# A change to a kernel

A Trainium2 kernel in raw Bass for eight cores. Each change is traced through the code before it is run; then its result is given, and at the end why.

## The inputs

From the reference program:

~~~python
kernel_name = 'mk_prb_d1_jaxref_1024_8ed6ed'
def setup_inputs(seed: int = 0):
    np.random.seed(seed)
    _w = jnp.asarray
    def _L0_attn_setup():
        import jax, jax.numpy as jnp
        import numpy as np
        N_HEADS = 16
        D_MODEL = 1024
        SEQ_LEN = 2048
        BATCH = 4
        key = jax.random.key(seed)
        k1, k2, k3 = jax.random.split(key, 3)
        std = 1.0 / np.sqrt(D_MODEL)
        x = jax.random.normal(k1, (BATCH, SEQ_LEN, D_MODEL), dtype=jnp.float32)
        w_qkv = std * jax.random.normal(k2, (D_MODEL, 3 * D_MODEL), dtype=jnp.float32)
        w_o = std * jax.random.normal(k3, (D_MODEL, D_MODEL), dtype=jnp.float32)
        return {'x': x, 'w_qkv': w_qkv, 'w_o': w_o}
    _L0_attn_in = _L0_attn_setup()
    def _L0_ffn_setup():
        import jax, jax.numpy as jnp
        import numpy as np
        B, T, D, F, E = (2, 1024, 1024, 4096, 8)
        EPS = 1e-06
        key = jax.random.key(seed)
        k = jax.random.split(key, 5)
        scale = 0.02
        return {'x': jax.random.normal(k[0], (B, T, D), dtype=jnp.float32), 'rms_w': jnp.ones((D,), dtype=jnp.float32), 'gate_w': jax.random.normal(k[1], (E, D), dtype=jnp.float32) * scale, 'W1': jax.random.normal(k[2], (E, D, F), dtype=jnp.float32) * scale, 'b1': jnp.zeros((E, F), dtype=jnp.float32), 'W2': jax.random.normal(k[3], (E, F, D), dtype=jnp.float32) * scale, 'b2': jnp.zeros((E, D), dtype=jnp.float32)}
    _L0_ffn_in = _L0_ffn_setup()
    _d = {
        "L0_attn_x": _L0_attn_in["x"],
        "L0_attn_w_qkv": _L0_attn_in["w_qkv"],
        "L0_attn_w_o": _L0_attn_in["w_o"],
        "L0_ffn_rms_w": _L0_ffn_in["rms_w"],
        "L0_ffn_gate_w": _L0_ffn_in["gate_w"],
        "L0_ffn_W1": _L0_ffn_in["W1"],
        "L0_ffn_b1": _L0_ffn_in["b1"],
        "L0_ffn_W2": _L0_ffn_in["W2"],
        "L0_ffn_b2": _L0_ffn_in["b2"],
    }
    _x0 = _d["L0_attn_x"]
    _d["L0_attn_x"] = jax.random.normal(jax.random.fold_in(jax.random.key(seed), 1), (2, 8192, 1024), dtype=_x0.dtype)
    del _x0
    return _d
~~~

## The kernel

This version passes the check below. Parts that the changes do not touch are left out, as marked.

~~~python
import numpy as np
import ml_dtypes
import concourse.bass as bass
import concourse.mybir as mybir
from concourse.bass import IndirectOffsetOnAxis
from concourse.bass_utils import run_bass_kernel_spmd
from contextlib import ExitStack
F32 = mybir.dt.float32
BF16 = mybir.dt.bfloat16
I32 = mybir.dt.int32
AF = mybir.ActivationFunctionType
ALU = mybir.AluOpType
AX = mybir.AxisListType
B, S, D = 2, 8192, 1024
H = 16
FF, NE = 4096, 8
TOWN, NCH = 2048, 16
NG = 16
NPAIR = 8
NB = 23
SC = 1.0 / 32.0
EPS_LN, EPS_RMS = 1e-5, 1e-6
NXR = 6
NXN = 4
NR = 3
NPT = 5
LAG = 3
VS = 66
RTF_J, RTF_B, RTF_P, RTF_E = 0, 128, 128 + 8 * NB, 128 + 8 * NB + 4
RTF_N = RTF_E + 128
ROUTE_STEPS = 13
NC0 = 2
class Unit:
    def __init__(self, p, t, kbs, c0):
        self.p, self.t, self.kbs, self.c0 = p, t, kbs, c0
        self.w = 128 * (4 - c0)
        self.diag = kbs[0] >= 16 * t
        self.first = kbs[0] == 0
        self.last = kbs[-1] == 16 * t + 15
# ... lines 40 to 52 left out
class Slot:
    def __init__(self, u, pv):
        self.u, self.pv, self.items = u, pv, []
class Plan:
    def __init__(self):
        self.units = U = _units()
        n = len(U)
        self.per = per = n // NPAIR
        self.slots = [Slot(None, None) for _ in range(4)]
# ... lines 62 to 66 left out
        u0 = 4
        tend = [u0 + u for u in range(n) if U[u].last]
        def spread(s0, s1, items):
            m = s1 - s0
            for i, it in enumerate(items):
                self.slots[s0 + i * m // len(items)].items.append(it)
        def pieces(p, g):
            return ([("K", p, g, a) for a in range(4)] + [("Q", p, g, 0)]
                    + [("V", p, g, a) for a in range(4)])
# ... lines 76 to 107 left out
        for s in tend[3:-1]:
            a_, b_ = self.slots[s + LAG + 1], self.slots[s + LAG + 2]
            mv = [it for it in b_.items if it[0] in ("K", "Q", "V")]
            b_.items = [it for it in b_.items if it not in mv]
            a_.items += mv
        busy = {s + LAG + k for s in tend for k in (0, 1, 2)}
        g0 = u0 + per + 2
        for ch in range(NCH):
            b = g0 + 15 * ch
            self.slots[b].items.append(("gload", ch))
            free = [s for s in range(b + 5, b + 20) if s not in busy]
            for k in range(4):
                self.slots[free[k]].items.append(("gdve", ch, k))
            self.slots[free[4]].items.append(("Y", 0, ch, 0))
            self.slots[free[4]].items.append(("gst", ch))
            self.slots[free[6]].items.append(("Y", 1, ch, 0))
# ... lines 124 to 131 left out
        self.slots[free[2]].items.append(("gexp",))
        for k in range(ROUTE_STEPS):
            self.slots[free[4 + k]].items.append(("tail",))
        b = free[4 + ROUTE_STEPS] - 20
        for ch in range(NCH):
            self.slots[b + 24 + 4 * ch].items.append(("xload", ch))
        self.last_of = last_of = {"K": 3, "Q": 0, "V": 3, "T": 0, "G": 0, "R": 0, "X": 0, "Y": 0}
        self.bank, self.prev, self.fin = {}, {}, {}
        holder, running, lastbank, end_slot = [None, None], set(), 1, {}
        for si, sl in enumerate(self.slots):
            for it in sl.items:
                if it[0] not in last_of:
                    continue
# ... lines 145 to 152 left out
                    lastbank = k
                    running.add(jb)
                if it[3] == last_of[it[0]]:
                    running.discard(jb)
                    self.fin[jb] = len(self.fin)
                    end_slot[jb] = si
        self.use_last = {}
        for jb in self.fin:
            if jb[0] in ("K", "Q", "V"):
                n_ = self.use(jb[1], jb[2])
                if n_ not in self.use_last or self.fin[jb] > self.fin[self.use_last[n_]]:
                    self.use_last[n_] = jb
        stored = max(i for i, sl in enumerate(self.slots) if ("store", NG - 1) in sl.items)
        for n_ in range(NG, NG * (NPAIR - 1)):
# ... lines 167 to 174 left out
    def use(self, p, g):
        return g if p < 2 else 16 * (p - 1) + g
class Waits:
    def __init__(self, eng):
        self.eng, self.seen = eng, {}
    def wait_ge(self, sem, n):
        if n > self.seen.get(sem.name, 0):
            self.seen[sem.name] = n
            self.eng.wait_ge(sem, n)
def _build():
    nc = bass.Bass("TRN2", target_bir_lowering=False)
    DT = nc.dram_tensor
# ... lines 187 to 192 left out
    w1q = DT("w1q", [NE * 4 * 128, 8 * 1024], F32, kind="ExternalInput").ap()
    w2q = DT("w2q", [NE * 4 * 128, 8 * 1024], F32, kind="ExternalInput").ap()
# ... lines 195 to 200 left out
    NSLOT = NB * 128
# ... lines 202 to 206 left out
    w2qb = DT("w2qb", [NE * 128, 8 * 1024], BF16, kind="Internal").ap()
    w1qb = DT("w1qb", [NE * 4 * 128, 8 * 1024], BF16, kind="Internal").ap()
    P = Plan()
    U = P.units
    def own_rows(ap, ch):
        return ap[512 * ch:512 * ch + 128, :]
    ctx = ExitStack()
    E = ctx.enter_context
    OT = E(nc.sbuf_tensor("OT", [128, NPAIR * TOWN], BF16))
    slot_i = E(nc.sbuf_tensor("msloti", [128, NCH], I32))
    wi32 = E(nc.sbuf_tensor("mwi32", [128, 4 * NB], I32))
    w20i = E(nc.sbuf_tensor("mw20i", [128, NB], I32))
    b1i32 = E(nc.sbuf_tensor("mb1i32", [128, NB], I32))
    b2i32 = E(nc.sbuf_tensor("mb2i32", [128, NB], I32))
    sc16 = E(nc.sbuf_tensor("msc16", [128, NCH], F32))
    pool = E(nc.sbuf_tensor("pool", [128, 53504], BF16))
    cut = [0]
    def carve(n):
        cut[0] += n
        return pool[:, cut[0] - n:cut[0]]
    KT0, VP0 = carve(S), carve(64 * 2 * VS)
    XT = [carve(8 * 512) for i in range(NR)]
    XR = [carve(2 * D).bitcast(F32) for i in range(NXR)]
    XN = [carve(D) for i in range(NXN)]
    WP = [carve(8 * 384) for i in range(2)]
    QT0 = carve(TOWN)
    W1S = [pool[:, q * 8192:(q + 1) * 8192] for q in range(4)]
    W2S = [pool[:, (4 + q) * 8192:(5 + q) * 8192] for q in range(2)]
    YSV = [pool[:, 49152 + i * 2 * D:49152 + (i + 1) * 2 * D].bitcast(F32) for i in range(2)]
    sem = nc.alloc_semaphore
    s_gw1 = [sem(f"s_gw1_{q}") for q in range(4)]
    s_gw2 = [sem(f"s_gw2_{q}") for q in range(4)]
    s_xsc = [sem(f"s_xscatter{i}") for i in range(4)]
    s_cast = sem("s_weight_cast")
    s_cast2 = sem("s_second_layer_cast")
    with ExitStack() as actx:
        Ea = actx.enter_context
        KT = [KT0, Ea(nc.sbuf_tensor("akt1", [128, S], BF16))[:]]
        VP = [VP0, Ea(nc.sbuf_tensor("avp1", [128, 64 * 2 * VS], BF16))[:]]
        QT = [QT0, Ea(nc.sbuf_tensor("aqt1", [128, TOWN], BF16))[:]]
        PT = [Ea(nc.sbuf_tensor(f"apt{i}", [128, 1024], BF16)) for i in range(NPT)]
        OB = [Ea(nc.sbuf_tensor(f"aob{i}", [128, 512], BF16)) for i in range(2)]
        rmsb = Ea(nc.sbuf_tensor("arms", [128, D], F32))
        cap = Ea(nc.sbuf_tensor("acap", [128, 4 * 128], BF16))
        idb = Ea(nc.sbuf_tensor("aid", [128, 128], BF16))
        rtc = Ea(nc.sbuf_tensor("artc", [128, 256], BF16))
        rtf = Ea(nc.sbuf_tensor("artf", [128, RTF_N], F32))
        gf = Ea(nc.sbuf_tensor("agf", [128, 8 * NE], F32))
        ghi = Ea(nc.sbuf_tensor("aghi", [128, 8 * NE], BF16))
        glo = Ea(nc.sbuf_tensor("aglo", [128, 8 * NE], BF16))
        eps5 = Ea(nc.sbuf_tensor("aeps5", [128, 1], F32))
        eps6 = Ea(nc.sbuf_tensor("aeps6", [128, 1], F32))
        bst = [Ea(nc.sbuf_tensor(f"abst{i}", [128, 48], F32)) for i in range(2)]
        mv = Ea(nc.sbuf_tensor("amv", [128, 128], F32))
        lnv = Ea(nc.sbuf_tensor("alnv", [128, 64], F32))
        rstd = Ea(nc.sbuf_tensor("arstd", [128, 64], F32))
        nmr = Ea(nc.sbuf_tensor("anmr", [128, 64], F32))
        msq = Ea(nc.sbuf_tensor("amsq", [128, NCH], F32))
        lnm = Ea(nc.sbuf_tensor("alnm", [128, NCH], F32))
        cc = Ea(nc.sbuf_tensor("acc", [128, NCH], F32))
        rl = Ea(nc.sbuf_tensor("arl", [128, 8], F32))
        Lg = Ea(nc.sbuf_tensor("aL", [128, 128], F32))
        Ld = Ea(nc.sbuf_tensor("aLd", [128, 128], F32))
        eg = Ea(nc.sbuf_tensor("aeg", [128, 128], F32))
        gmx = Ea(nc.sbuf_tensor("agmx", [128, NCH], F32))
        gsum = Ea(nc.sbuf_tensor("agsum", [128, NCH], F32))
        ohb = Ea(nc.sbuf_tensor("aoh", [128, 128], BF16))
        pt2 = Ea(nc.sbuf_tensor("apre", [128, 256], F32))
        off = Ea(nc.sbuf_tensor("aoff", [128, (NCH + 1) * NE], F32))
        t128 = Ea(nc.sbuf_tensor("at128", [128, 128], F32))
        nblk = Ea(nc.sbuf_tensor("anblk", [128, NE], F32))
        first = Ea(nc.sbuf_tensor("afirst", [128, NE], F32))
        base = Ea(nc.sbuf_tensor("abase", [128, NE], F32))
        slotf = Ea(nc.sbuf_tensor("aslotf", [128, NCH], F32))
        tb = Ea(nc.sbuf_tensor("atb", [128, NB * NE], F32))
        ebl = Ea(nc.sbuf_tensor("aebl", [128, NB], F32))
        skip = Ea(nc.sbuf_tensor("askip", [128, NB], F32))
        wif = Ea(nc.sbuf_tensor("awif", [128, 4 * NB], F32))
        w20f = Ea(nc.sbuf_tensor("aw20f", [128, NB], F32))
        bif = Ea(nc.sbuf_tensor("abif", [128, NB], F32))
        ps_s = [Ea(nc.psum_tensor(f"pss{i}", [128, 1024], F32)) for i in range(2)]
        ps_o = [Ea(nc.psum_tensor(f"pso{i}", [128, 512], F32)) for i in range(2)]
        ps_j = [Ea(nc.psum_tensor(f"psj{i}", [128, 512], F32)) for i in range(2)]
        XG = [XR[0], XR[1]]
        X2 = [XR[2], XR[3]]
        HL = [(XN[0], XN[1]), (XN[2], XN[3])]
        HLT = [(XR[4 + i].bitcast(BF16)[:, 0:1024], XR[4 + i].bitcast(BF16)[:, 1024:2048])
               for i in range(2)]
        XSB = [XR[i // 2].bitcast(BF16)[:, (i % 2) * 1024:(i % 2 + 1) * 1024] for i in range(4)]
# ... lines 296 to 301 left out
        s_xn = sem("s_normalised")
        s_xst = [sem(f"s_groups_stored{i}") for i in range(NR)]
# ... lines 304 to 308 left out
        s_zf = sem("s_zero_fill")
        s_qk = sem("s_scores")
        s_exp = sem("s_exp")
        s_msk = sem("s_masked")
        s_pv = sem("s_values")
        s_oev = sem("s_tile_out")
        s_pj = sem("s_job_sums")
        s_pjev = sem("s_job_out")
        s_dv = sem("s_dve_chain")
        s_ac = sem("s_act_chain")
        s_gx = [sem(f"s_gate_x{i}") for i in range(2)]
        s_cc = sem("s_cc")
        s_msq = sem("s_msq")
        s_hl = sem("s_gate_hilo")
        s_hs = [sem(f"s_gate_stored{i}") for i in range(2)]
        s_gd = sem("s_gate_diff")
        s_ge = sem("s_gate_exp")
        s_slot = sem("s_slots_ready")
        s_xch = [sem(f"s_xchunk{i}") for i in range(4)]
        with nc.Block("att") as blk:
            @blk.gpsimd
            def _(g_):
                w = Waits(g_)
                for p in range(2):
                    g_.dma_start(WP[p], wp[p * 128:(p + 1) * 128, :]).then_inc(s_w[p], 16)
                for e in range(NE):
                    w.wait_ge(s_xn, 4 * (2 + e * 14 // NE))
                    g_.dma_start(w2qb[e * 128:(e + 1) * 128, :], w2q[e * 512:e * 512 + 128, :]).then_inc(s_cast2, 16)
                for ci in range(NC0):
                    w.wait_ge(s_pv, 60 + 30 * ci)
                    g_.dma_start(w1qb[ci * 128:(ci + 1) * 128, :], w1q[ci * 128:(ci + 1) * 128, :]
                                 ).then_inc(s_cast, 16)
                for ph in range(1, NPAIR):
                    for p in ((2, 3) if ph == 1 else (ph + 2,)):
                        if p < NPAIR:
                            w.wait_ge(s_pj, P.fin[("V", p - 2, NG - 1)] + 1)
                            g_.dma_start(WP[p % 2], wp[p * 128:(p + 1) * 128, :]).then_inc(s_w[p % 2], 16)
                    if ph == 3:
                        w.wait_ge(s_slot, 1)
                        w.wait_ge(s_zf, 16 * NB)
                        for ch in range(NCH):
                            w.wait_ge(s_xch[ch % 4], 16 * (ch // 4 + 1))
                            g_.indirect_dma_start(
                                xsort_sp[:, :], IndirectOffsetOnAxis(slot_i[:, ch:ch + 1], 0),
                                XSB[ch % 4], None).then_inc(s_xsc[ch % 4], 16)
                    if ph == NPAIR - 1:
                        break
                    n0, n1 = NC0 + (ph - 1) * (32 - NC0) // 6, NC0 + ph * (32 - NC0) // 6
                    for ci in range(n0, n1):
                        w.wait_ge(s_pv, P.per * ph + (ci - n0) * P.per // (n1 - n0))
                        r = ci * 128
                        g_.dma_start(w1qb[r:r + 128, :], w1q[r:r + 128, :]).then_inc(s_cast, 16)
                last_row = g_.to_reg(NE * 512 - 1)
                u7 = P.per * (NPAIR - 1)
                w.wait_ge(s_cast, 16 * 32)
                w.wait_ge(s_cast2, 16 * NE)
                w.wait_ge(s_qk, u7)
                w.wait_ge(s_pv, u7)
                w.wait_ge(s_pj, P.fin[P.use_last[NG * (NPAIR - 1) - 1]] + 1)
                for i in range(4):
                    w.wait_ge(s_xsc[i], 16 * (NCH // 4))
                for q in range(4):
# ... lines 371 to 373 left out
                g_.indirect_dma_start(W2S[0], None, w2qb[:, :], IndirectOffsetOnAxis(w20i[:, 0:1], 0),
                                      bounds_check=g_.to_reg(NE * 128 - 1), oob_is_err=False).then_inc(s_gw2[0], 16)
                g_.indirect_dma_start(W2S[1], None, w2q[:, :], IndirectOffsetOnAxis(wi32[:, NB:NB + 1], 0),
                                      bounds_check=last_row, oob_is_err=False).then_inc(s_gw2[1], 16)
            @blk.sync
            def _(sy):
                w = Waits(sy)
                def load_x(s_):
                    if s_ >= NXR:
                        w.wait_ge(s_xn, s_ - NXR + 1)
                    sy.dma_start(XR[s_ % NXR], x_str[s_ * 128:(s_ + 1) * 128, :]).then_inc(s_x[s_ % NXR], 16)
                for s_ in range(NXR):
                    load_x(s_)
                sy.dma_start(idb[:], id_in).then_inc(s_id, 16)
                for dst, src in ((cap, cap_in), (rtc, rtc_in), (rtf, rtf_in),
                                 (rmsb, rms_bc), (gf, gate_t)):
                    sy.dma_start(dst[:], src).then_inc(s_cst, 16)
                for sl in P.slots:
                    for it in sl.items:
                        if it[0] == "zero":
                            w.wait_ge(s_ini, 1)
                            sy.dma_start(xsort_sp[it[1] * 128:(it[1] + 1) * 128, :],
                                         OT[:, 7 * TOWN:7 * TOWN + D]).then_inc(s_zf, 16)
                        elif it[0] == "prep":
                            s_ = 4 * it[1] + it[2]
                            if s_ + NXR < 4 * NG:
                                load_x(s_ + NXR)
                        elif it[0] == "store":
                            g = it[1]
                            w.wait_ge(s_pjev, P.fin[("X", 0, 4 * g + 3)] + 1)
                            sy.dma_start(xnt_sp[g * 128:(g + 1) * 128, :], XT[g % NR]).then_inc(s_xst[g % NR], 16)
                        elif it[0] == "reread":
                            n_ = it[1]
                            w.wait_ge(s_pj, P.fin[P.use_last[n_ - NR]] + 1)
                            for i in range(NR):
                                w.wait_ge(s_xst[i], 16 * len(range(i, NG, NR)))
                            sy.dma_start(XT[n_ % NR], xnt_sp[(n_ % NG) * 128:(n_ % NG + 1) * 128, :]
                                         ).then_inc(s_rr[n_ % NR], 16)
                        elif it[0] == "gload":
                            ch = it[1]
                            w.wait_ge(s_xn, 4 * NG)
                            if ch >= 2:
                                w.wait_ge(s_hl, ch - 1)
# ... lines 417 to 422 left out
                        elif it[0] == "xload":
                            ch = it[1]
                            w.wait_ge(s_slot, 1)
                            w.wait_ge(s_hs[0], 16 * (NCH // 2))
                            w.wait_ge(s_hs[1], 16 * (NCH // 2))
# ... lines 428 to 431 left out
            def _(t):
                w = Waits(t)
                def scores(u):
                    x = U[u]
                    w.wait_ge(s_exp, u - 1)
                    for g in range(4 * x.t, 4 * x.t + 4):
                        w.wait_ge(s_pjev, P.fin[("Q", x.p, g)] + 1)
                    w.wait_ge(s_pjev, P.fin[("K", x.p, x.kbs[-1] // 4)] + 1)
                    q0 = x.t * 512 + x.c0 * 128
                    for i, kb in enumerate(x.kbs):
                        for h in range(2):
                            ins = t.matmul(ps_s[u % 2][:, h * 512 + i * x.w:h * 512 + (i + 1) * x.w],
                                           KT[x.p % 2][h * 64:(h + 1) * 64, kb * 128:(kb + 1) * 128],
                                           QT[x.p % 2][h * 64:(h + 1) * 64, q0:q0 + x.w],
                                           start=True, stop=True)
                    ins.then_inc(s_qk, 1)
                def values(u):
                    x = U[u]
                    if x.first and u:
                        w.wait_ge(s_oev, P.tile_of[u - 1] + 1)
                    w.wait_ge(s_pjev, P.fin[("V", x.p, x.kbs[-1] // 4)] + 1)
                    if x.diag:
                        w.wait_ge(s_msk, P.mask_at[u])
                    else:
                        w.wait_ge(s_exp, u + 1)
                    for i, kb in enumerate(x.kbs):
                        for h in range(2):
                            for c in range(x.c0, 4):
                                a = h * 512 + i * x.w + (c - x.c0) * 128
                                ins = t.matmul(ps_o[h][:, c * 65:(c + 1) * 65],
                                               PT[u % NPT][:, a:a + 128], VPv[x.p % 2][:, kb, h, 0:65],
                                               start=(x.first and c == 0), stop=(x.last and i == 3 and c == 3),
                                               skip_group_check=True)
                    ins.then_inc(s_pv, 1)
                def group_ready(p, g):
                    n_ = P.use(p, g)
                    if n_ < NG:
                        w.wait_ge(s_pjev, P.fin[("X", 0, 4 * n_ + 3)] + 1)
                    else:
                        w.wait_ge(s_rr[n_ % NR], 16 * len(range(NG + (n_ - NG) % NR, n_ + 1, NR)))
                    return XT[n_ % NR].rearrange("p (c t) -> p c t", c=8)
                def piece(it):
                    kind, p, g, a = it
                    jb = it[:3]
                    ps = ps_j[P.bank[jb]]
                    if a == 0 and P.prev[jb] is not None:
                        w.wait_ge(s_pjev, P.fin[P.prev[jb]] + 1)
                    if kind in ("K", "Q", "V"):
                        w.wait_ge(s_w[p % 2], 16 * (p // 2 + 1))
                        xt = group_ready(p, g)
                        wv = WP[p % 2].rearrange("p (c j) -> p c j", c=8)
                    if kind == "K":
                        for cd in (2 * a, 2 * a + 1):
# ... lines 485 to 499 left out
                    elif kind == "X":
                        w.wait_ge(s_id, 16)
                        w.wait_ge(s_xn, g + 1)
                        for cd in range(8):
                            ins = t.transpose(ps[:].bitcast(BF16)[:, cd * 128:(cd + 1) * 128],
                                              XN[g % NXN][:, cd * 128:(cd + 1) * 128], idb[:])
                    elif kind == "Y":
                        w.wait_ge(s_hl, g + 1)
                        for cd in range(8):
                            ins = t.transpose(ps[:].bitcast(BF16)[:, cd * 128:(cd + 1) * 128],
                                              HL[g % 2][p][:, cd * 128:(cd + 1) * 128], idb[:])
                    elif kind == "G":
                        w.wait_ge(s_pjev, P.fin[("Y", 1, g)] + 1)
                        hiT = HLT[g % 2][0].rearrange("p (c t) -> p c t", c=8)
                        loT = HLT[g % 2][1].rearrange("p (c t) -> p c t", c=8)
                        for cd in range(8):
                            e0 = cd * NE
                            t.matmul(ps[:, 0:NE], hiT[:, cd, :], ghi[:, e0:e0 + NE], start=(cd == 0), stop=False)
                            t.matmul(ps[:, 0:NE], hiT[:, cd, :], glo[:, e0:e0 + NE], start=False, stop=False)
# ... lines 519 to 524 left out
                    if a == P.last_of[kind]:
                        ins.then_inc(s_pj, 1)
                w.wait_ge(s_ini, 2)
                for sl in P.slots:
# ... lines 529 to 536 left out
            def _(s):
                w = Waits(s)
                nac = [0]
                def inv_root(dst, tmp, src, eps):
                    s.activation(tmp, src, AF.Ln, bias=eps[:]).then_inc(s_ac, 1)
                    nac[0] += 1
                    s.wait_ge(s_ac, nac[0])
                    return s.activation(dst, tmp, AF.Exp, scale=-0.5)
                def rstd_group(g):
                    w.wait_ge(s_bn, g + 1)
                    inv_root(rstd[:, 4 * g:4 * g + 4], lnv[:, 4 * g:4 * g + 4], mvv[:, 4 * g:4 * g + 4, 1],
                             eps5).then_inc(s_rstd, 1)
                w.wait_ge(s_ini, 1)
                rstd_group(0)
                for sl in P.slots:
                    if sl.u is not None:
                        u = sl.u
                        x = U[u]
                        w.wait_ge(s_qk, u + 1)
                        w.wait_ge(s_pv, u - NPT + 1)
                        n = len(x.kbs) * x.w
                        s.activation(PT[u % NPT][:].rearrange("p (h q) -> p h q", h=2)[:, :, 0:n],
                                     ps_s[u % 2][:].rearrange("p (h q) -> p h q", h=2)[:, :, 0:n],
                                     AF.Exp, scale=SC).then_inc(s_exp, 1)
                    for it in sl.items:
                        if it[0] == "prep":
# ... lines 563 to 565 left out
                            if s_ >= NXN:
                                w.wait_ge(s_pj, P.fin[("X", 0, s_ - NXN)] + 1)
                            s.activation(XN[s_ % NXN], XR[s_ % NXR], AF.Identity,
                                         bias=nmr[:, s_:s_ + 1], scale=rstd[:, s_:s_ + 1]).then_inc(s_xn, 1)
                            if i == 3 and g + 1 < NG:
                                rstd_group(g + 1)
                        elif it[0] == "gload" and it[1] == 0:
                            w.wait_ge(s_msq, 1)
                            inv_root(cc[:], lnm[:], msq[:], eps6).then_inc(s_cc, 1)
                        elif it[0] == "gexp":
                            w.wait_ge(s_gd, 1)
                            s.activation(eg[:], Ld[:], AF.Exp).then_inc(s_ge, 1)
            @blk.vector
            def _(v):
                w = Waits(v)
                ndv = [0]
                def step(ins):
                    ndv[0] += 1
                    ins.then_inc(s_dv, 1)
                    v.wait_ge(s_dv, ndv[0])
                def stats(g, i):
                    s_ = 4 * g + i
                    w.wait_ge(s_x[s_ % NXR], 16 * (s_ // NXR + 1))
                    b = bst[g % 2]
                    v.bn_stats(b[:, i * 12:i * 12 + 6], XR[s_ % NXR][:, 0:512])
                    ins = v.bn_stats(b[:, i * 12 + 6:i * 12 + 12], XR[s_ % NXR][:, 512:1024])
                    if i == 3:
                        step(ins)
                        for k in range(4):
                            ins = v.bn_aggr(mv[:, 8 * g + 2 * k:8 * g + 2 * k + 2], b[:, k * 12:k * 12 + 12])
                        ins.then_inc(s_bn, 1)
                def job_out(it):
                    kind, p, g = it[:3]
                    jb = it[:3]
                    ps = ps_j[P.bank[jb]]
                    w.wait_ge(s_pj, P.fin[jb] + 1)
                    if kind == "K":
                        ins = v.tensor_copy(KT[p % 2][:, g * 512:(g + 1) * 512], ps[:])
                    elif kind == "Q":
                        ins = v.tensor_copy(QT[p % 2][:, g * 128:(g + 1) * 128], ps[:, 0:128])
                    elif kind == "V":
                        ins = v.tensor_copy(VPv[p % 2][:, 4 * g:4 * g + 4, :, 0:64],
                                            ps[:].rearrange("p (b h j) -> p b h j", b=4, h=2))
                    elif kind == "T":
                        if p == 7:
                            w.wait_ge(s_zf, 16 * NB)
                        ins = v.tensor_copy(OT[:, p * TOWN + g * 512:p * TOWN + (g + 1) * 512], ps[:])
                    elif kind == "X":
                        gx = g // 4
                        if gx >= NR:
                            w.wait_ge(s_pj, P.fin[P.use_last[gx - NR]] + 1)
                            w.wait_ge(s_xst[gx % NR], 16 * (gx // NR))
                        ins = v.tensor_copy(
                            XT[gx % NR].rearrange("p (c t) -> p c t", c=8)[:, :, (g % 4) * 128:(g % 4 + 1) * 128],
                            ps[:].bitcast(BF16).rearrange("p (c t) -> p c t", c=8))
                    elif kind == "Y":
                        if g >= 2:
                            w.wait_ge(s_pj, P.fin[("G", 0, g - 2)] + 1)
                        ins = v.tensor_copy(HLT[g % 2][p], ps[:].bitcast(BF16))
                    elif kind == "G":
                        ins = v.tensor_copy(Lg[:, g * NE:(g + 1) * NE], ps[:, 0:NE])
                    elif kind == "R":
                        ins = v.tensor_copy(pt2[:], ps[:, 0:256])
                    ins.then_inc(s_pjev, 1)
                def mask(u):
                    x = U[u]
                    w.wait_ge(s_exp, u + 1)
                    k = len(x.kbs)
                    r = x.kbs[0] % 4
                    pt = PT[u % NPT][:].rearrange("p (h q) -> p h q", h=2)[:, :, 0:k * x.w]
                    pt = pt.rearrange("p h (k q) -> p h k q", k=k)[:, :, :, 0:128]
                    cp = cap[:, r * 128:(r + k) * 128].rearrange("p (k q) -> p k q", k=k)
                    for h in range(2):
                        ins = v.tensor_tensor(pt[:, h], pt[:, h], cp, ALU.min)
                    ins.then_inc(s_msk, 1)
                def tile_out(i):
                    p, tt = i // 4, i % 4
                    w.wait_ge(s_pv, P.tile_last[i] + 1)
                    if i >= 2:
                        w.wait_ge(s_pj, P.fin[("T", (i - 2) // 4, (i - 2) % 4)] + 1)
                    ov = [ps_o[h][:, 0:260].rearrange("p (c j) -> p c j", c=4) for h in range(2)]
                    v.reciprocal(rl[:, 0:4], ov[0][:, :, 64])
# ... lines 648 to 654 left out
                def gate_chunk(ch, k):
                    xg, x2 = XG[ch % 2], X2[ch % 2]
                    hi, lo = HL[ch % 2]
                    if k == 0:
                        w.wait_ge(s_gx[ch % 2], 16 * (ch // 2 + 1))
                        w.wait_ge(s_cc, 1)
                        if ch >= 2:
                            w.wait_ge(s_pj, P.fin[("Y", 1, ch - 2)] + 1)
                            w.wait_ge(s_hs[ch % 2], 16 * (ch // 2))
                        else:
                            w.wait_ge(s_xn, 4 * NG)
                            w.wait_ge(s_pj, P.fin[("X", 0, 4 * NG - 1)] + 1)
                        step(v.tensor_scalar(xg, xg, mv[:, 8 * ch:8 * ch + 1], rstd[:, 4 * ch:4 * ch + 1],
                                             ALU.subtract, ALU.mult))
# ... lines 669 to 672 left out
                    else:
                        v.scalar_tensor_tensor(lo, hi, -1.0, x2, ALU.mult, ALU.add).then_inc(s_hl, 1)
                def gate_tail():
                    l3 = Lg[:].rearrange("p (c e) -> p c e", e=NE)
                    d3 = Ld[:].rearrange("p (c e) -> p c e", e=NE)
                    c3 = t128[:].rearrange("p (c e) -> p c e", e=NE)
                    v.wait_ge(s_pjev, P.fin[("G", 0, NCH - 1)] + 1)
                    step(v.reduce_max(gmx[:], l3, axis=AX.X))
                    mb = gmx[:].unsqueeze(2).broadcast_to([128, NCH, NE])
                    step(v.tensor_tensor(c3, l3, mb, ALU.is_equal))
                    step(v.tensor_tensor(d3, l3, mb, ALU.subtract))
                    yield
                    step(v.tensor_mul(t128[:], t128[:], rtf[:, RTF_E:RTF_E + 128]))
                    step(v.reduce_max(gmx[:], c3, axis=AX.X))
                    v.tensor_tensor(ohb[:].rearrange("p (c e) -> p c e", e=NE), c3,
                                    gmx[:].unsqueeze(2).broadcast_to([128, NCH, NE]),
                                    ALU.is_equal).then_inc(s_gd, 1)
                    yield
                    w.wait_ge(s_ge, 1)
                    v.wait_ge(s_pjev, P.fin[("R", 0, 0)] + 1)
                    step(v.reduce_sum(gsum[:], eg[:].rearrange("p (c e) -> p c e", e=NE), axis=AX.X))
                    step(v.reciprocal(sc16[:], gsum[:]))
                    step(v.memset(off[:, 0:NE], 0.0))
                    step(v.memset(first[:, 0:1], 0.0))
                    yield
                    for ch in range(NCH):
# ... lines 699 to 739 left out
                    step(v.reduce_sum(slotf[:], t128[:].rearrange("p (c e) -> p c e", e=NE), axis=AX.X))
                    v.tensor_copy(slot_i[:], slotf[:]).then_inc(s_slot, 1)
                tail = gate_tail()
                v.memset(eps5[:], EPS_LN)
# ... lines 744 to 752 left out
                for sl in P.slots:
                    if sl.u is not None and sl.u >= 1 and U[sl.u - 1].diag:
                        mask(sl.u - 1)
                    if sl.u is None and sl.pv == len(U) - LAG:
                        mask(len(U) - 1)
                    for it in sl.items:
                        if it[0] in P.last_of:
                            if it[3] == P.last_of[it[0]]:
                                job_out(it)
                        elif it[0] == "prep":
                            g, i = it[1], it[2]
                            if i == 0:
                                w.wait_ge(s_rstd, g + 1)
                                v.scalar_tensor_tensor(nmr[:, 4 * g:4 * g + 4], mvv[:, 4 * g:4 * g + 4, 0], -1.0,
# ... lines 767 to 796 left out
    with ExitStack() as mctx:
        Em = mctx.enter_context
        w1s = W1S
        w2s = W2S + [Em(nc.sbuf_tensor(f"mw2{i}", [128, 8 * 1024], BF16))[:] for i in range(2, 4)]
        wob = Em(nc.sbuf_tensor("mwo", [128, 8 * D], BF16))
        b1blk = [Em(nc.sbuf_tensor(f"mb1{i}", [128, 32], F32)) for i in range(2)]
        b2blk = [Em(nc.sbuf_tensor(f"mb2{i}", [128, D], F32)) for i in range(2)]
        xsT = [Em(nc.sbuf_tensor(f"mxt{i}", [128, 8 * 128], BF16)) for i in range(2)]
        hsl = [Em(nc.sbuf_tensor(f"mhs{i}", [128, 8 * 128], BF16)) for i in range(4)]
        ysv = YSV
        YG = [w1s[0].bitcast(F32)[:, i * D:(i + 1) * D] for i in range(4)]
        XO = [w1s[1].bitcast(F32)[:, i * D:(i + 1) * D] for i in range(4)]
        OU = [w1s[2].bitcast(F32)[:, i * D:(i + 1) * D] for i in range(4)]
        ps_h = [Em(nc.psum_tensor(f"mph{i}", [128, 512], F32)) for i in range(4)]
        ps_y = Em(nc.psum_tensor("mpy", [128, 1024], F32))
        ps_w = [Em(nc.psum_tensor(f"mpw{i}", [128, 512], F32)) for i in range(2)]
        PW = [ps_w, ps_h[0:2], ps_h[2:4]]
        with nc.Block("moe") as blk:
# ... lines 815 to 818 left out
                def load_xt(b):
                    if b >= 2:
                        sy.wait_ge(s_h, 32 * (b - 1))
                    sy.dma_start_transpose(xsT[b % 2][:].rearrange("p (c t) -> p c t", c=8),
                                           xsort_sp[128 * b:128 * (b + 1), :]).then_inc(s_xt[b % 2], 16)
# ... lines 824 to 842 left out
            @blk.gpsimd
            def _(g_):
                last_row = g_.to_reg(NE * 512 - 1)
                last_row0 = g_.to_reg(NE * 128 - 1)
                for b in range(NB):
                    if b == NB - 3:
                        g_.dma_start(wob[:], w_o_in).then_inc(s_wol, 16)
                    if b >= 2:
                        g_.wait_ge(s_silu, 32 * (b - 1))
                    g_.indirect_dma_start(b1blk[b % 2][:], None, b1r[:, :],
                                          IndirectOffsetOnAxis(b1i32[:, b:b + 1], 0)).then_inc(s_gb1[b % 2], 16)
                    if b >= 2:
                        g_.wait_ge(s_yev, b - 1)
                    g_.indirect_dma_start(b2blk[b % 2][:], None, b2_in[:, :],
                                          IndirectOffsetOnAxis(b2i32[:, b:b + 1], 0)).then_inc(s_gb2[b % 2], 16)
                    for kind, q in ((1, 0), (1, 1), (2, 0), (1, 2), (2, 1), (1, 3), (2, 2), (2, 3)):
# ... lines 859 to 861 left out
                        if kind == 1:
                            if b >= 1:
                                g_.wait_ge(s_h, 32 * (b - 1) + 8 * (q + 1))
                            g_.indirect_dma_start(w1s[q], None, w1qb[:, :], at, bounds_check=last_row,
                                                  oob_is_err=False).then_inc(s_gw1[q], 16)
                        else:
                            if b >= 1:
                                g_.wait_ge(s_w2d, 4 * (b - 1) + q + 1)
                            if q == 0:
                                at = IndirectOffsetOnAxis(w20i[:, b:b + 1], 0)
                            g_.indirect_dma_start(w2s[q], None, (w2q if q else w2qb)[:, :], at,
                                                  bounds_check=last_row if q else last_row0,
                                                  oob_is_err=False).then_inc(s_gw2[q], 16)
                g_.wait_ge(s_h, 32 * NB)
                for i in range(2):
                    g_.wait_ge(s_yst[i], 16 * ((NB + 1 - i) // 2))
# ... lines 878 to 898 left out
                def w2_phase(b, q):
                    t.wait_ge(s_gw2[q], 16 * (b + 1))
                    if q == 0 and b >= 1:
                        t.wait_ge(s_yev, b)
                    for ffc in range(8):
                        t.wait_ge(s_silu, 32 * b + 8 * q + ffc + 1)
                        for dn in range(2):
                            ins = t.matmul(ps_y[:, dn * 512:(dn + 1) * 512],
                                           hsl[q][:, ffc * 128:(ffc + 1) * 128],
                                           w2s[q][:, ffc * 1024 + dn * 512:ffc * 1024 + (dn + 1) * 512],
                                           start=(q == 0 and ffc == 0), stop=(q == 3 and ffc == 7))
                    ins.then_inc(s_w2d, 1)
# ... lines 911 to 932 left out
            def _(s):
                for b in range(NB):
                    s.wait_ge(s_gb1[b % 2], 16 * (b // 2 + 1))
                    for q in range(4):
                        if b >= 1:
                            s.wait_ge(s_w2d, 4 * (b - 1) + q + 1)
                        for ffc in range(8):
                            nh = 32 * b + 8 * q + ffc
                            s.wait_ge(s_h, nh + 1)
                            s.activation(hsl[q][:, ffc * 128:(ffc + 1) * 128], ps_h[nh % 4][:, 0:128], AF.Silu,
                                         bias=b1blk[b % 2][:, q * 8 + ffc:q * 8 + ffc + 1]).then_inc(s_silu, 1)
# ... lines 944 to 951 left out
                def y_plus_x(tc):
                    v.wait_ge(s_yg[tc % 4], 16 * (tc // 4 + 1))
                    v.wait_ge(s_xo[tc % 4], 16 * (tc // 4 + 1))
                    if tc >= 4:
                        v.wait_ge(s_ost[tc % 4], 16 * (tc // 4))
                    v.scalar_tensor_tensor(OU[tc % 4], YG[tc % 4], sc16[:, tc:tc + 1], XO[tc % 4],
                                           ALU.mult, ALU.add).then_inc(s_yx, 1)
# ... lines 959 to 968 left out
_CACHE = {}
def _host_prep(inputs):
# ... lines 971 to 985 left out
    w1q = np.ascontiguousarray(
        w1.reshape(NE, 8, 128, 4, 1024).transpose(0, 3, 2, 1, 4).reshape(NE * 4 * 128, 8 * 1024))
    w2q = np.ascontiguousarray(
        w2.reshape(NE, 4, 8, 128, 1024).transpose(0, 1, 3, 2, 4).reshape(NE * 4 * 128, 8 * 1024))
# ... lines 990 to 993 left out
    rtf[:, RTF_J:RTF_J + 128] = np.tile(128.0 * np.arange(16) + 1.0, 8)[None, :]
    rtf[:, RTF_B:RTF_B + 8 * NB] = np.repeat(np.arange(NB), 8)[None, :]
    rtf[:, RTF_P:RTF_P + 4] = np.arange(128)[:, None] + 128.0 * np.arange(4)[None, :]
    rtf[:, RTF_E:RTF_E + 128] = np.tile(8.0 - np.arange(8), 16)[None, :]
# ... lines 998 to 1015 left out
def kernel(**inputs):
    if "nc" not in _CACHE:
        _CACHE["nc"] = _build()
    nc = _CACHE["nc"]
    in_maps, rows_all = _host_prep(inputs)
    res = run_bass_kernel_spmd(nc, in_maps, core_ids=list(range(8)))
    out = np.empty((B, S, D), dtype=np.float32)
    for c in range(8):
        b_, rows = rows_all[c]
        out[b_].reshape(S, D)[rows] = res.results[c]["out"]
    return out
~~~

## The check

Each version is built for the chip and then run in the instruction-level simulator with its race detector on. The run must end, and the outputs must be finite and agree with the reference within bounds. A version can fail by a data race, a semaphore race, a deadlock, NaN or inf, wrong values, a read of memory that it has not written, or a refusal by the build. The simulator fills memory that was never written with NaN and refuses most reads of bytes that still belong to an earlier tile.

## Change 1, to the kernel above

~~~diff
--- before.py
+++ after.py
@@ -29,7 +29,9 @@
 RTF_J, RTF_B, RTF_P, RTF_E = 0, 128, 128 + 8 * NB, 128 + 8 * NB + 4
 RTF_N = RTF_E + 128
 ROUTE_STEPS = 13
-NC0 = 2
+NXA = 32
+NCAST = 32 + NE
+CAST_FROM = 60
 class Unit:
     def __init__(self, p, t, kbs, c0):
         self.p, self.t, self.kbs, self.c0 = p, t, kbs, c0
@@ -111,10 +113,10 @@
             b_.items = [it for it in b_.items if it not in mv]
             a_.items += mv
         busy = {s + LAG + k for s in tend for k in (0, 1, 2)}
-        g0 = u0 + per + 2
+        g0 = u0 + per + 10
         for ch in range(NCH):
             b = g0 + 15 * ch
-            self.slots[b].items.append(("gload", ch))
+            self.slots[b - 8].items.append(("gload", ch))
             free = [s for s in range(b + 5, b + 20) if s not in busy]
             for k in range(4):
                 self.slots[free[k]].items.append(("gdve", ch, k))
@@ -135,6 +137,10 @@
         b = free[4 + ROUTE_STEPS] - 20
         for ch in range(NCH):
             self.slots[b + 24 + 4 * ch].items.append(("xload", ch))
+            self.slots[b + 29 + 4 * ch].items.append(("scatter", ch))
+        s0, s1 = u0 + CAST_FROM, u0 + per * (NPAIR - 1) - 30
+        for ci in range(NCAST):
+            self.slots[s0 + ci * (s1 - s0) // NCAST].items.append(("cast", ci))
         self.last_of = last_of = {"K": 3, "Q": 0, "V": 3, "T": 0, "G": 0, "R": 0, "X": 0, "Y": 0}
         self.bank, self.prev, self.fin = {}, {}, {}
         holder, running, lastbank, end_slot = [None, None], set(), 1, {}
@@ -156,6 +162,17 @@
                     running.discard(jb)
                     self.fin[jb] = len(self.fin)
                     end_slot[jb] = si
+        for p in range(2, NPAIR):
+            self.slots[end_slot[("V", p - 2, NG - 1)] + 1].items.append(("wload", p))
+        self.act_out = {("X", 0, s_) for s_ in range(NXA)}
+        self.nth, n_v, n_a = {}, 0, 0
+        for jb in self.fin:
+            if jb in self.act_out:
+                n_a += 1
+                self.nth[jb] = n_a
+            else:
+                n_v += 1
+                self.nth[jb] = n_v
         self.use_last = {}
         for jb in self.fin:
             if jb[0] in ("K", "Q", "V"):
@@ -237,8 +254,7 @@
     s_gw1 = [sem(f"s_gw1_{q}") for q in range(4)]
     s_gw2 = [sem(f"s_gw2_{q}") for q in range(4)]
     s_xsc = [sem(f"s_xscatter{i}") for i in range(4)]
-    s_cast = sem("s_weight_cast")
-    s_cast2 = sem("s_second_layer_cast")
+    s_cast = [sem(f"s_weight_cast{i}") for i in range(2)]
     with ExitStack() as actx:
         Ea = actx.enter_context
         KT = [KT0, Ea(nc.sbuf_tensor("akt1", [128, S], BF16))[:]]
@@ -314,6 +330,7 @@
         s_oev = sem("s_tile_out")
         s_pj = sem("s_job_sums")
         s_pjev = sem("s_job_out")
+        s_xev = sem("s_x_out_by_act")
         s_dv = sem("s_dve_chain")
         s_ac = sem("s_act_chain")
         s_gx = [sem(f"s_gate_x{i}") for i in range(2)]
@@ -331,37 +348,36 @@
                 w = Waits(g_)
                 for p in range(2):
                     g_.dma_start(WP[p], wp[p * 128:(p + 1) * 128, :]).then_inc(s_w[p], 16)
-                for e in range(NE):
-                    w.wait_ge(s_xn, 4 * (2 + e * 14 // NE))
-                    g_.dma_start(w2qb[e * 128:(e + 1) * 128, :], w2q[e * 512:e * 512 + 128, :]).then_inc(s_cast2, 16)
-                for ci in range(NC0):
-                    w.wait_ge(s_pv, 60 + 30 * ci)
-                    g_.dma_start(w1qb[ci * 128:(ci + 1) * 128, :], w1q[ci * 128:(ci + 1) * 128, :]
-                                 ).then_inc(s_cast, 16)
-                for ph in range(1, NPAIR):
-                    for p in ((2, 3) if ph == 1 else (ph + 2,)):
-                        if p < NPAIR:
+                for si, sl in enumerate(P.slots):
+                    for it in sl.items:
+                        if it[0] == "wload":
+                            p = it[1]
                             w.wait_ge(s_pj, P.fin[("V", p - 2, NG - 1)] + 1)
                             g_.dma_start(WP[p % 2], wp[p * 128:(p + 1) * 128, :]).then_inc(s_w[p % 2], 16)
-                    if ph == 3:
-                        w.wait_ge(s_slot, 1)
-                        w.wait_ge(s_zf, 16 * NB)
-                        for ch in range(NCH):
+                        elif it[0] == "scatter":
+                            ch = it[1]
+                            w.wait_ge(s_slot, 1)
+                            w.wait_ge(s_zf, 16 * NB)
                             w.wait_ge(s_xch[ch % 4], 16 * (ch // 4 + 1))
                             g_.indirect_dma_start(
                                 xsort_sp[:, :], IndirectOffsetOnAxis(slot_i[:, ch:ch + 1], 0),
                                 XSB[ch % 4], None).then_inc(s_xsc[ch % 4], 16)
-                    if ph == NPAIR - 1:
-                        break
-                    n0, n1 = NC0 + (ph - 1) * (32 - NC0) // 6, NC0 + ph * (32 - NC0) // 6
-                    for ci in range(n0, n1):
-                        w.wait_ge(s_pv, P.per * ph + (ci - n0) * P.per // (n1 - n0))
-                        r = ci * 128
-                        g_.dma_start(w1qb[r:r + 128, :], w1q[r:r + 128, :]).then_inc(s_cast, 16)
+                        elif it[0] == "cast":
+                            ci = it[1]
+                            w.wait_ge(s_pv, sl.pv)
+                            if ci >= 2:
+                                w.wait_ge(s_cast[ci % 2], 16 * (ci // 2))
+                            if ci % 5 == 4:
+                                e = ci // 5
+                                dst, srcw = w2qb[e * 128:(e + 1) * 128, :], w2q[e * 512:e * 512 + 128, :]
+                            else:
+                                r = (ci - ci // 5) * 128
+                                dst, srcw = w1qb[r:r + 128, :], w1q[r:r + 128, :]
+                            g_.dma_start(dst, srcw).then_inc(s_cast[ci % 2], 16)
                 last_row = g_.to_reg(NE * 512 - 1)
                 u7 = P.per * (NPAIR - 1)
-                w.wait_ge(s_cast, 16 * 32)
-                w.wait_ge(s_cast2, 16 * NE)
+                for i in range(2):
+                    w.wait_ge(s_cast[i], 16 * (NCAST // 2))
                 w.wait_ge(s_qk, u7)
                 w.wait_ge(s_pv, u7)
                 w.wait_ge(s_pj, P.fin[P.use_last[NG * (NPAIR - 1) - 1]] + 1)
@@ -400,7 +416,8 @@
                                 load_x(s_ + NXR)
                         elif it[0] == "store":
                             g = it[1]
-                            w.wait_ge(s_pjev, P.fin[("X", 0, 4 * g + 3)] + 1)
+                            for s_ in range(4 * g, 4 * g + 4):
+                                w.wait_ge(s_xev if s_ < NXA else s_pjev, P.nth[("X", 0, s_)])
                             sy.dma_start(xnt_sp[g * 128:(g + 1) * 128, :], XT[g % NR]).then_inc(s_xst[g % NR], 16)
                         elif it[0] == "reread":
                             n_ = it[1]
@@ -435,8 +452,8 @@
                     x = U[u]
                     w.wait_ge(s_exp, u - 1)
                     for g in range(4 * x.t, 4 * x.t + 4):
-                        w.wait_ge(s_pjev, P.fin[("Q", x.p, g)] + 1)
-                    w.wait_ge(s_pjev, P.fin[("K", x.p, x.kbs[-1] // 4)] + 1)
+                        w.wait_ge(s_pjev, P.nth[("Q", x.p, g)])
+                    w.wait_ge(s_pjev, P.nth[("K", x.p, x.kbs[-1] // 4)])
                     q0 = x.t * 512 + x.c0 * 128
                     for i, kb in enumerate(x.kbs):
                         for h in range(2):
@@ -449,7 +466,7 @@
                     x = U[u]
                     if x.first and u:
                         w.wait_ge(s_oev, P.tile_of[u - 1] + 1)
-                    w.wait_ge(s_pjev, P.fin[("V", x.p, x.kbs[-1] // 4)] + 1)
+                    w.wait_ge(s_pjev, P.nth[("V", x.p, x.kbs[-1] // 4)])
                     if x.diag:
                         w.wait_ge(s_msk, P.mask_at[u])
                     else:
@@ -466,7 +483,7 @@
                 def group_ready(p, g):
                     n_ = P.use(p, g)
                     if n_ < NG:
-                        w.wait_ge(s_pjev, P.fin[("X", 0, 4 * n_ + 3)] + 1)
+                        w.wait_ge(s_xev if 4 * n_ + 3 < NXA else s_pjev, P.nth[("X", 0, 4 * n_ + 3)])
                     else:
                         w.wait_ge(s_rr[n_ % NR], 16 * len(range(NG + (n_ - NG) % NR, n_ + 1, NR)))
                     return XT[n_ % NR].rearrange("p (c t) -> p c t", c=8)
@@ -475,7 +492,7 @@
                     jb = it[:3]
                     ps = ps_j[P.bank[jb]]
                     if a == 0 and P.prev[jb] is not None:
-                        w.wait_ge(s_pjev, P.fin[P.prev[jb]] + 1)
+                        w.wait_ge(s_xev if P.prev[jb] in P.act_out else s_pjev, P.nth[P.prev[jb]])
                     if kind in ("K", "Q", "V"):
                         w.wait_ge(s_w[p % 2], 16 * (p // 2 + 1))
                         xt = group_ready(p, g)
@@ -509,7 +526,7 @@
                             ins = t.transpose(ps[:].bitcast(BF16)[:, cd * 128:(cd + 1) * 128],
                                               HL[g % 2][p][:, cd * 128:(cd + 1) * 128], idb[:])
                     elif kind == "G":
-                        w.wait_ge(s_pjev, P.fin[("Y", 1, g)] + 1)
+                        w.wait_ge(s_pjev, P.nth[("Y", 1, g)])
                         hiT = HLT[g % 2][0].rearrange("p (c t) -> p c t", c=8)
                         loT = HLT[g % 2][1].rearrange("p (c t) -> p c t", c=8)
                         for cd in range(8):
@@ -569,6 +586,17 @@
                                          bias=nmr[:, s_:s_ + 1], scale=rstd[:, s_:s_ + 1]).then_inc(s_xn, 1)
                             if i == 3 and g + 1 < NG:
                                 rstd_group(g + 1)
+                        elif it[:3] in P.act_out:
+                            s_ = it[2]
+                            g = s_ // 4
+                            w.wait_ge(s_pj, P.fin[it[:3]] + 1)
+                            if g >= NR:
+                                w.wait_ge(s_pj, P.fin[P.use_last[g - NR]] + 1)
+                                w.wait_ge(s_xst[g % NR], 16 * (g // NR))
+                            s.activation(
+                                XT[g % NR].rearrange("p (c t) -> p c t", c=8)[:, :, (s_ % 4) * 128:(s_ % 4 + 1) * 128],
+                                ps_j[P.bank[it[:3]]][:].bitcast(BF16).rearrange("p (c t) -> p c t", c=8),
+                                AF.Identity).then_inc(s_xev, 1)
                         elif it[0] == "gload" and it[1] == 0:
                             w.wait_ge(s_msq, 1)
                             inv_root(cc[:], lnm[:], msq[:], eps6).then_inc(s_cc, 1)
@@ -676,7 +704,7 @@
                     l3 = Lg[:].rearrange("p (c e) -> p c e", e=NE)
                     d3 = Ld[:].rearrange("p (c e) -> p c e", e=NE)
                     c3 = t128[:].rearrange("p (c e) -> p c e", e=NE)
-                    v.wait_ge(s_pjev, P.fin[("G", 0, NCH - 1)] + 1)
+                    v.wait_ge(s_pjev, P.nth[("G", 0, NCH - 1)])
                     step(v.reduce_max(gmx[:], l3, axis=AX.X))
                     mb = gmx[:].unsqueeze(2).broadcast_to([128, NCH, NE])
                     step(v.tensor_tensor(c3, l3, mb, ALU.is_equal))
@@ -689,7 +717,7 @@
                                     ALU.is_equal).then_inc(s_gd, 1)
                     yield
                     w.wait_ge(s_ge, 1)
-                    v.wait_ge(s_pjev, P.fin[("R", 0, 0)] + 1)
+                    v.wait_ge(s_pjev, P.nth[("R", 0, 0)])
                     step(v.reduce_sum(gsum[:], eg[:].rearrange("p (c e) -> p c e", e=NE), axis=AX.X))
                     step(v.reciprocal(sc16[:], gsum[:]))
                     step(v.memset(off[:, 0:NE], 0.0))
@@ -757,7 +785,7 @@
                         mask(len(U) - 1)
                     for it in sl.items:
                         if it[0] in P.last_of:
-                            if it[3] == P.last_of[it[0]]:
+                            if it[3] == P.last_of[it[0]] and it[:3] not in P.act_out:
                                 job_out(it)
                         elif it[0] == "prep":
                             g, i = it[1], it[2]
~~~

### Trace

1. Hunks in order.
- `NC0` goes; `NXA = 32`, `NCAST = 32 + NE` = 40, `CAST_FROM = 60` come.
- `g0` rises by 8 while `gload` stays at the old slot through `b - 8`, so the windows for gdve, Y, gst, G and the tail move 8 slots later.
- Slot items `scatter`, `cast` and `wload` are added; `act_out` and `nth` split job numbering in two.
- `s_cast` becomes two semaphores, `s_cast2` goes, `s_xev` is new.
- The gpsimd body walks slots.
- Every printed wait on `s_pjev` takes `nth`; X jobs 0..31 are evacuated from `ps_j` to `XT` by ScalarE, and VectorE skips them.

2. Does the new numbering match execution? `nth` walks `self.fin`, filled in slot and item order. VectorE and ScalarE walk `sl.items` in that order, and each increments its own semaphore once per job. X jobs 0..31 therefore get nth 1..32 on `s_xev`, provided they are placed in ascending order. Other jobs count 1, 2, ... on `s_pjev`. No printed wait still pairs `s_pjev` with `P.fin[...] + 1`. The left-out lines (tile_out, part of piece, 417–422, 767–796) cannot be checked for one.

3. Does each consumer get the right semaphore? `group_ready` tests `4 * n_ + 3 < NXA`: group 0 gives 3, `s_xev` ≥ 4; group 7 gives 31, `s_xev` ≥ 32; group 8 gives 35, `s_pjev`. Since 32 divides by 4, no group straddles engines, so the last job's wait covers the other three. `store` waits on all four.

4. PSUM bank reuse: a piece with `a == 0` waits on `s_xev if P.prev[jb] in P.act_out else s_pjev` with `P.nth[P.prev[jb]]`. The old single counter implied every earlier evacuation, but the needed one is exactly the previous holder. ScalarE reads one `ps_j` bank after `s_pj` ≥ fin+1. The PSUM page says two engines must not touch one bank and quadrant together. The next matmul there waits for the reader, and a VectorE evacuation of the other job uses the other bank. That closes.

5. Are the XT buffers safe when ScalarE writes them? For `g >= NR` it waits for `P.use_last[g - NR]` and `s_xst[g % NR]` ≥ 16*(g//NR). Group 3: users of group 0 done, `s_xst[0]` ≥ 16. Group 7: users of group 4, `s_xst[1]` ≥ 32, which counts the stores of groups 1 and 4. Group 8 on VectorE overwrites XT[2] after group 5 on ScalarE: its wait on group 5's last projection follows TensorE's wait on `s_xev` ≥ 24, so the write after write is ordered through TensorE.

6. Is the operand legal? The source is 512 fp32 bitcast to 1024 bf16, viewed as 8×128, and the destination is an 8×128 strided SBUF slice. ScalarE reads PSUM at any dtype and writes SBUF here. Identity on bf16 preserves the value.

7. Can ScalarE blocked on X stall the exp chain into a cycle? In slot si it first does exp(u), then waits for the X job in that slot's items. TensorE needs for that `s_xn` from an earlier prep and `s_exp` ≥ u-1, both earlier in ScalarE's order, and the bank's previous evacuation, by ScalarE or VectorE. values(u-3) needs mask(u-3), which VectorE does in slot u-2 after `s_exp` ≥ u-2. The store of group g-3 precedes by about one group. A `use_last` later than the X item would now block exp as well; the placement lines (76–107) are left out. VectorE had the same wait, and blocking it already stalled masks and other evacuations, so the placement had to be in order. `rstd_group(g+1)` waits for stats that VectorE performs at the same prep item. Walking items in order gives a consistent schedule on the printed lines.

8. Cast slots: s0 = 64, s1 = 4 + 140*7 - 30 = 954 with per = 140 (from the unit widths, as `_units` is left out). ci = 0 sits at slot 64, ci = 20 at 509, ci = 39 at 931. `sl.pv` should be about u-3, 57 at the first, not None. Parity waits: ci = 2 needs `s_cast[0]` ≥ 16, ci = 3 `s_cast[1]` ≥ 16, ci = 39 needs `s_cast[1]` ≥ 304 after 19 earlier odd casts. One cast per semaphore is in flight, as the DMA page wants. The end wait is 16*20 = 320 on each; 20 even and 20 odd casts give it.

9. Do casts cover every row? `ci % 5 == 4` gives e = 0 at ci 4 and e = 7 at ci 39. Others: ci 0→0, ci 5→4, ci 38→31. So 32 blocks of `w1qb` and 8 of `w2qb` are written, and the first gathers on the same engine come after both waits.

10. `wload` sits one slot after the end of V(p-2, 15) and keeps its `s_pj` wait. It is appended after bank assignment, so `fin` is untouched. p = 2..7 are each loaded once, alternating `s_w`. Gpsimd's blockers before it lie at earlier slots, so K(p, 0) is not starved.

11. Scatter: xload at b+24+4ch, scatter at b+29+4ch. The xload of ch presumably waits for scatter ch-4 (lines 428–431 left out), at b+13+4ch, eleven slots earlier. `s_slot` comes from the tail before xload 0. The waits on `s_slot`, `s_zf` and `s_xch` survive, so only the position moved. Four scatters per `s_xsc` still match the final wait of 64.

12. Gate shift: gload ch waits `s_hl` ≥ ch-1, produced by gdve of ch-2 around b-22, before b-8. gst of ch-2 also precedes gload ch in sync's order. The new windows start at 159+15ch; the one at 279 holds busy slots 286–288, leaving 12 free slots, so the printed indices fit. XG is still taken over only after `s_xn` ≥ 64, and HL after X job 63. Printed bank-assignment lines are partial, so a Y landing beside two running jobs cannot be excluded.

13. Nothing found breaks. The riskiest access is ScalarE's write of XT from `ps_j`; `w.wait_ge(s_pj, P.fin[P.use_last[g - NR]] + 1)`, the `s_xst` wait and the prev-holder wait on `s_xev` close it. The remaining doubt is in left-out placement and bank lines. The forecast is a pass.

Verdict before the run: it passes the check (chance of passing: 85 in 100).

### Result

The version passed the check. It also gave the right result on a Trainium2 chip.

## Why change 1 passed

A near version deadlocked:

~~~text
DeadlockException: Deadlock detected!
simulate(): machine quiescent with 5 timeline(s) still parked — deadlock:
  Core 0: DVE waits for ACT, ACT waits for PE, PE waits for DVE.
  Core 0: DVE is stuck at I-25935 (EventSemaphore, just before kernel.py:667): s_exp (Sem137) is 133 and must be >= 134. ACT I-22256 (Activation, kernel.py:575) would add 1, but comes 2 instructions after I-22254, where ACT is stuck; 986 more instructions would add to it.
[cut]
~~~

From that version to this one:

~~~diff
--- before.py
+++ after.py
@@ -454,5 +454,5 @@
                     for g in range(4 * x.t, 4 * x.t + 4):
                         w.wait_ge(s_pjev, P.nth[("Q", x.p, g)])
-                    w.wait_ge(s_pjev, P.fin[("K", x.p, x.kbs[-1] // 4)] + 1)
+                    w.wait_ge(s_pjev, P.nth[("K", x.p, x.kbs[-1] // 4)])
                     q0 = x.t * 512 + x.c0 * 128
                     for i, kb in enumerate(x.kbs):
@@ -467,5 +467,5 @@
                     if x.first and u:
                         w.wait_ge(s_oev, P.tile_of[u - 1] + 1)
-                    w.wait_ge(s_pjev, P.fin[("V", x.p, x.kbs[-1] // 4)] + 1)
+                    w.wait_ge(s_pjev, P.nth[("V", x.p, x.kbs[-1] // 4)])
                     if x.diag:
                         w.wait_ge(s_msk, P.mask_at[u])
~~~

The change splits one ordered job count in two. `self.act_out` gives X jobs 0 to 31 to ScalarE, which raises `s_xev`; VectorE skips them through `it[:3] not in P.act_out`. `s_pjev` therefore counts VectorE's jobs only, while `P.fin` still numbers all jobs. A wait on `P.fin[...] + 1` asks for too much by the number of ScalarE jobs finished earlier, up to 32. `P.nth`, counted separately for each engine, equals what the owner has added once that job is out.

The near version differs only in the K wait of `scores` and the V wait of `values`, both left at `P.fin[...] + 1`. Its run shows the effect. DVE is at an `s_exp` wait, 133 against 134, which fits `mask(133)`. ACT I-22254 sits two instructions before the exp, likely its `s_qk` wait. PE waits for DVE, likely at one of the two inflated `s_pjev` waits; the message does not print that instruction. The missing counts could come only from later VectorE jobs whose sums PE must issue after that wait, so the ring closes. Earlier inflated waits could pass because enough later jobs were already out.

The rule comes from the code: a threshold must count only increments that its semaphore receives. The passing run bears out `nth`.

The trace in hindsight. Step 2 decided it: it counts X jobs to 32 on `s_xev`, the rest on `s_pjev`, and finds no printed `s_pjev` wait left on `P.fin[...] + 1`. Steps 3 and 4 check the split for groups 0, 7 and 8 and for bank reuse. Steps 7, 8, 11 and 12 lean on left-out lines: the X placement, `sl.pv` at the first cast, the xload wait and bank assignment. The run settles that the order neither deadlocks nor races in the simulator, and the chip's right result adds one good run there; neither prints those lines.

To carry over. When some jobs of an ordered count move to another engine with its own semaphore, check that every wait on the old semaphore is renumbered to the jobs still raising it, since a threshold left on the joint numbering can deadlock.
